# A change to a kernel

A Trainium2 kernel in raw Bass. Each change is traced through the code before it is run; then its result is given, and at the end why.

## The inputs

From the reference program:

~~~python
kernel_name = 'mk_conv_seq_d4_conv_nchw64_r4_4caf64'
~~~

The reference program's inputs, by name, type and shape:

~~~text
x: float32 [8, 16, 64, 64]
L0_conv_gn_w: float32 [16]
L0_conv_gn_b: float32 [16]
L0_conv_gate_w: float32 [16, 16]
L0_conv_gate_b: float32 [16]
L0_conv_upd_w: float32 [16, 16]
L0_conv_upd_b: float32 [16]
L1_conv_w1: float32 [96, 16]
L1_conv_g1: float32 [96]
L1_conv_b1: float32 [96]
L1_conv_m1: float32 [96]
L1_conv_v1: float32 [96]
L1_conv_wd: float32 [96, 1, 3, 3]
L1_conv_g2: float32 [96]
L1_conv_b2: float32 [96]
L1_conv_m2: float32 [96]
L1_conv_v2: float32 [96]
L1_conv_we: float32 [8, 16, 96]
L1_conv_g3: float32 [16]
L1_conv_b3: float32 [16]
L1_conv_m3: float32 [16]
L1_conv_v3: float32 [16]
L1_conv_wr: float32 [8, 16]
L1_conv_br: float32 [8]
L2_conv_w1: float32 [16, 16, 3, 3]
L2_conv_b1: float32 [16]
L2_conv_ow1: float32 [18, 16, 3, 3]
L2_conv_ob1: float32 [18]
L2_conv_g1: float32 [16]
L2_conv_be1: float32 [16]
L2_conv_w2: float32 [16, 16, 3, 3]
L2_conv_b2: float32 [16]
L2_conv_ow2: float32 [18, 16, 3, 3]
L2_conv_ob2: float32 [18]
L2_conv_g2: float32 [16]
L2_conv_be2: float32 [16]
L3_conv_centers1: float32 [16, 144]
L3_conv_gamma1: float32 [16]
L3_conv_beta1: float32 [16]
L3_conv_centers2: float32 [16, 144]
L3_conv_gamma2: float32 [16]
L3_conv_beta2: float32 [16]
~~~

## The kernel

This version passes the check below. Parts that the changes do not touch are left out, as marked.

~~~python
from contextlib import ExitStack
import numpy as np
import concourse.bass as bass
from concourse import mybir
F32 = mybir.dt.float32
I32 = mybir.dt.int32
BF16 = mybir.dt.bfloat16
ALU = mybir.AluOpType
ACT = mybir.ActivationFunctionType
AX = mybir.AxisListType
P = 128
B, C, H, W = 8, 16, 64, 64
N = H * W
CH = 512
NCH = N // CH
PIECE = N // 4
CR = CH // W
HID, NT = 96, B * 96 // P
Q = 32
NG3 = HID // Q
NGRP = B * NG3
E = 8
K = 9
PW = W + 2
# ... lines 25 to 33 left out
WB = [11, 11, 10]
NU = len(WB)
# ... lines 36 to 41 left out
TW = 22
# ... lines 43 to 49 left out
CHUNKS = [(8 * c + 1 if c else 0, min(8 * c + 9, H)) for c in range(NCHUNK)]
# ... lines 51 to 54 left out
REACH = 67
SPAN = REACH + 1
NG = 5
VEC = {}
for name, width in [("gn_w", 1), ("gn_b", 1), ("gate_b", 1), ("upd_b", 1), ("g3", 1), ("b3", 1), ("m3", 1),
# ... lines 60 to 79 stand in the diff
                    ("blkhot", BLK), ("steps", 2 * SPAN + 1), ("rows", BR), ("columns", W), ("ident_q", Q), ("ramp", W),
                    ("minus_q", 1), ("image4", 4), ("limit", 1), ("minus_limit", 1), ("mid", 1)]:
    CONST[name] = (sum(w for _, w in CONST.values()), width)
NCONST = sum(w for _, w in CONST.values())
def constants():
    c = np.zeros((P, NCONST), np.float32)
    p = np.arange(P)
    def put(name, value):
        o, w = CONST[name]
        c[:, o:o + w] = value
    put("ident", p[:, None] == p[None, :])
    put("same_image", p[:, None] // C == p[None, :] // C)
    put("same_channel", p[:, None] % C == p[None, :] % C)
    put("same_pair", p[:, None] // 2 == p[None, :] // 2)
    put("blkhot", p[:, None] % BLK == np.arange(BLK)[None, :])
# ... lines 95 to 112 left out
def build(nc, x, const, entries, vectors, weights, offset_weights, hidden_weights, out):
    with ExitStack() as ctx:
        SIZE = 53200
        arena = ctx.enter_context(nc.sbuf_tensor("arena", [P, SIZE], F32))
        taken = [0]
        def place(width, at=None):
            if at is None:
                at = taken[0]
                taken[0] += width
            assert at + width <= SIZE, (at, width)
            return at
        def ap(at, dims, p0=0, pn=P):
            return bass.AP(arena, at + p0 * SIZE, [[SIZE, pn]] + [list(d) for d in dims])
        def cols(at, n, p0=0, pn=P):
            return ap(at, [[1, n]], p0, pn)
        CON = place(NCONST)
        VE = place(NVEC)
        WR = place(NWREP)
        def con(name, i=0, n=None):
            o, w = CONST[name]
            return cols(CON + o + i, w if n is None else n)
# ... lines 134 to 151 stand in the diff
        assert 2 * K * Q <= (2 + NT) * P and K * 64 <= NGRP * Q and 2 * K * Q + K * 64 <= NT * K * Q
        BIG = taken[0]
        T_HID = [place(N) for _ in range(NT)]
        T_PAD = [place(PADN) for _ in range(4)]
        XIN = place(N)
        INS = ER * W
        GS = ER * TW
        RING = 3
# ... lines 160 to 162 left out
        assert (NB - 1) % 3 == 0
        G = IN_AT[2] + INK
        YA = G + RING * 3 * GS
        XA = YA + N
# ... lines 167 to 188 left out
        def ps(bank, off, n, pn=P):
            return psum[0:pn, bank, off:off + n]
# ... lines 191 to 194 left out
        def ap_ps(bank, dims, off=0):
            return bass.AP(psum, bank * CH + off, [[8 * CH, P]] + [list(d) for d in dims])
        def sem(name):
            return ctx.enter_context(nc.semaphore(name))
# ... lines 199 to 204 left out
        s_w0, s_hw, s_wo = sem("gate_weights_ready"), sem("hidden_weights_loaded"), sem("out_weights_ready")
        s_xr0, s_xr1 = [sem("pair_0_spread_0"), sem("pair_0_spread_1")], [sem("pair_1_spread_0"), sem("pair_1_spread_1")]
        s_xr2, s_xr3 = sem("pair_2_spread"), sem("pair_3_spread")
        s_dvd = sem("depthwise_halves_by_vector")
        s_woz = sem("out_weights_cleared")
        s_lz, s_gb, s_lb = sem("scan_resets_written"), sem("layer0_biases_ready"), sem("layer0_bias_products_ready")
        s_gate, s_upd = sem("gate_products_ready"), sem("update_products_ready")
# ... lines 212 to 218 stand in the diff
        s_c1 = sem("hidden_products_ready")
        s_relu = sem("hidden_chunks_written")
        s_clip = sem("hidden_halves_clipped")
        s_dw, s_dwa = sem("depthwise_products_ready"), sem("depthwise_relu_written")
        s_diag = sem("diagonals_ready")
# ... lines 224 to 227 left out
        s_wc, s_ws = sem("convolution_weights_loaded"), sem("sample_weights_loaded")
        s_ob = sem("offset_bias_ready")
# ... lines 230 to 256 left out
        HALF = N // 2
        HALF_ROWS = H // 2 + 2
        def dw_bank(step):
            return 0 if (len(TENSOR_HALVES) - 1 - step) % 2 == 0 else 4
        def blocks_before(step):
            return 2 + sum(len(blocks) for blocks in BLOCKS[:step])
# ... lines 263 to 273 stand in the diff
        NBV = 2 * NT + 1 + NG3
        BV = small(NBV)
        BT2 = small(NT)
        S3, B3 = small(1), small(1)
        WDS = small(NT * K)
        XS = small(1)
        FM = small(4 * 4 * 8)
        FMAX = small(8)
        OB = small(2)
        OBQ = small(4)
        COUNT = small(1)
        ENTRY = small(6)
        LAST = small(1)
        C2 = small(2)
        T0, T1, T2, T3, T4, T5 = T_HID
# ... lines 289 to 350 left out
        def _(sp):
# ... lines 352 to 355 left out
            sp.dma_start(cols(CON, NCONST), const).then_inc(s_const, 16)
            sp.dma_start(cols(VE, NVEC), vectors).then_inc(s_vec, 16)
            sp.dma_start(cols(WR, NWREP), weights).then_inc(s_wrep, 16)
            sp.dma_start(cols(W_HID, NT * P), hidden_weights).then_inc(s_hw, 16)
            sp.wait_ge(s_padz, 1)
            for first in (0, W + HALO):
                for r in range(2):
                    sp.dma_start(bass.AP(xt_d.tensor, (r * XQ + first) * 4 * H * C, [[H * C, 4 * HALO], [1, H * C]]),
                                 cols(T_PAD[3], H * C, 0, 4 * HALO)).then_inc(s_zp, 16)
            for pair in (0, 2):
                for ch in range(NCH):
                    sp.wait_ge(s_xsum, ch + 1)
                    sp.dma_start(cols(spread_pair(pair, ch // 4), CH, Q * (ch % 4), Q),
                                 cols(XIN + ch * CH, CH, Q * pair, Q)
                                 ).then_inc(s_xr0[ch // 4] if pair == 0 else s_xr2, 16)
# ... lines 371 to 378 left out
            def arrange_batch(L, n):
                sp.wait_ge(s_ds[min(SLOTS * n + SLOTS, H - 1) // BLK], 64 * (L + 1))
# ... lines 381 to 384 left out
                def taps(ky, at, step, row, rows):
                    for axis in range(2):
                        sp.dma_start(bass.AP(batch_d.tensor, (2 * n * ER + axis * in_rows(n)) * W + at,
                                             [[2 * NB * INS, B], [step, 3], [1, rows * W]]),
                                     bass.AP(off_d.tensor, (axis * B * KP + 3 * (ky + 1)) * N + row * W,
                                             [[KP * N, B], [N, 3], [1, rows * W]])).then_inc(s_ar[n % 4], 16)
# ... lines 391 to 403 left out
            sp.wait_ge(s_c1, NCH * NT)
# ... lines 405 to 436 left out
        def _(dve):
            v = nc.vector
            count = [0]
            def link(ins):
                count[0] += 1
                ins.then_inc(s_v, 1)
                dve.wait_ge(s_v, count[0])
# ... lines 444 to 464 left out
            for ch in range(NCH):
                if ch % 2 == 0:
                    dve.wait_ge(s_x[ch // 2], 16)
                ins = chunk_stats(XIN, ch)
            link(ins)
            channel_stats()
            dve.wait_ge(s_vec, 16)
            v.tensor_scalar(cols(BV, NT), vec("v1", 0, NT), EPS, None, ALU.add)
            v.tensor_scalar(cols(BV + NT, NT), vec("v2", 0, NT), EPS, None, ALU.add)
# ... lines 474 to 479 stand in the diff
                return v.tensor_tensor(ap(at, [[width, B], [1, width]]),
                                       ap(WR + WREP[name][0], [[0, B], [1, width]]),
                                       ap(CON + o, [[C, B], [0, width]]), ALU.mult)
            by_image(W_GATE, "gate", C).then_inc(s_w0, 1)
            by_image(W_UPD, "upd", C).then_inc(s_w0, 1)
            norm_coefficients(0, 2, vec("gn_w"), vec("gn_b"))
            dve.wait_ge(s_coef, 1)
            dve.wait_ge(s_w0, 2)
            v.tensor_scalar(cols(W_GATE_X, P), cols(W_GATE, P), cols(NC_, 1), None, ALU.mult).then_inc(s_w0, 1)
            v.tensor_scalar(cols(W_UPD_X, P), cols(W_UPD, P), cols(NC_, 1), None, ALU.mult).then_inc(s_w0, 1)
            dve.wait_ge(s_lb, 1)
            v.tensor_tensor(cols(UB, 1), ps(7, 1, 1), vec("upd_b"), ALU.add)
            link(v.tensor_tensor(cols(GB, 1), ps(7, 0, 1), vec("gate_b"), ALU.add))
# ... lines 493 to 498 left out
            link(v.tensor_tensor(cols(B2Q + NG3, NG3), cols(SD2, NG3), vec("g2q", 0, NG3), ALU.mult))
# ... lines 500 to 504 left out
            link(v.tensor_tensor(cols(B2Q, NG3), vec("b2q", 0, NG3), cols(B2Q, NG3), ALU.subtract))
# ... lines 506 to 508 left out
            v.tensor_tensor(ap(WDS, [[K, NT], [1, K]]), ap(VE + VEC["wd"][0], [[K, NT], [1, K]]),
                            ap(BN + 2 * NT, [[1, NT], [0, K]]), ALU.mult).then_inc(s_bnc, 1)
            dve.wait_ge(s_gb, 1)
            dve.wait_ge(s_lz, 1)
            for ch in range(NCH):
                at = ch * CH
                dve.wait_ge(s_g_act, ch + 1)
                dve.wait_ge(s_upd, ch + 1)
                v.scalar_tensor_tensor(cols(T0 + at, CH), ps(4 + ch % 4, 0, CH), cols(UB, 1), cols(T3 + at, CH),
                                       ALU.add, ALU.mult).then_inc(s_blend, 1)
                dve.wait_ge(s_blend, ch + 1)
                link(v.tensor_tensor_scan(cols(T4 + at, CH), cols(T1 + at, CH), cols(T0 + at, CH), 0.0, ALU.mult,
                                          ALU.add))
                ins = v.tensor_tensor(ap(T5 + ch * CR, [[1, CR], [H, W]]), ap(T3 + at, [[W, CR], [1, W]]),
                                      ap(T4 + at, [[W, CR], [1, W]]), ALU.mult)
            link(ins)
# ... lines 525 to 545 stand in the diff
                part = cols(T_PAD[t % 4] + first * PW, (end - first) * PW)
                v.tensor_scalar(part, part, 6.0, None, ALU.min).then_inc(s_clip, 1)
            def clip_depthwise(step):
                t, half = TENSOR_HALVES[step]
                dve.wait_ge(s_dwa, 4 * step + 4)
                part = cols(T_HID[t] + half * HALF, HALF)
                v.tensor_scalar(part, part, 6.0, None, ALU.min).then_inc(s_hid, 1)
            def depthwise(t, half, first, end):
                if first == 0:
                    dve.wait_ge(s_clip, 2 * t + 2)
                acc = ap(T_HID[t] + half * HALF, [[W, H // 2], [1, W]])
                for k in range(first, end):
                    tap = ap(T_PAD[t % 4] + (half * H // 2 + k // 3) * PW + k % 3, [[PW, H // 2], [1, W]])
                    weight = cols(WDS + t * K + k, 1)
                    if k == 0:
                        link(v.tensor_scalar(acc, tap, weight, cols(BT2 + t, 1), ALU.mult, ALU.add))
                    else:
                        link(v.scalar_tensor_tensor(acc, tap, weight, acc, ALU.mult, ALU.add))
                if end == K:
# ... lines 565 to 634 stand in the diff
            v.memset(ap(XA + 3 * XW - 2, [[XW, H], [1, 4]]), 0.0)
            link(v.memset(cols(XA + (H + 2) * XW + 2, XN - (H + 2) * XW - 2), 0.0))
            for ch in range(NCH):
                dve.wait_ge(s_projn, ch + 1)
                v.tensor_tensor(xa_rows(ch), ap(PROJ + (ch % 2) * CH, [[W, CR], [1, W]]),
                                ap(XIN + ch * CH, [[W, CR], [1, W]]), ALU.add).then_inc(s_xa, 1)
            def copy_columns(L, g_):
                dve.wait_ge(s_tp, 8 * L + g_ + 1)
                v.tensor_copy(ap(XT + 4 * g_ * C, [[C, 4], [H // 2 * C, B], [1, C]]),
                              ap_ps(g_, [[P, 4], [C, B], [1, C]])).then_inc(s_xtv, 1)
            def bound_offsets(L, m):
# ... lines 646 to 651 left out
                v.tensor_tensor(ap(d1, [[W, 4 * 8], [1, W]], 0, 64), ap(d1, [[W, 4 * 8], [1, W]], 0, 64),
                                ap(CON + CONST["ramp"][0], [[0, 4 * 8], [1, W]], 0, 64), ALU.add).then_inc(s_d1, 1)
            def reach(L, m):
# ... lines 655 to 657 left out
                if m == 3:
                    dve.wait_ge(s_red, 4 * (L + 1))
                    v.tensor_reduce(cols(FMAX, 8), ap(FM, [[1, 8], [8, 16]]), AX.X, ALU.max).then_inc(s_am, 1)
            def batch(L, n):
# ... lines 662 to 665 left out
                for u in range(NU):
                    unit = NU * n + u
                    part = lambda at: ap(at + u * TW, [[W, rows], [1, 2 * WB[u]]])
                    term = lambda d: ap(g_at(unit, d), [[TW, rows], [1, 2 * WB[u]]])
                    dve.wait_ge(s_nd, UNITS * L + unit + 1)
                    v.scalar_tensor_tensor(term(0), term(0), 0.0, part(tx), ALU.min, ALU.mult)
                    v.scalar_tensor_tensor(term(1), term(1), 1.0, part(tx), ALU.subtract, ALU.mult)
                    v.scalar_tensor_tensor(term(2), part(ty), 0.0, part(tx), ALU.min, ALU.mult).then_inc(s_g, 1)
                    if u == 1 and 1 <= n < NB - 1:
                        spread_windows(L, n + 1)
            def spread_windows(L, n):
                c, parts = window_rows(n)
                dve.wait_ge(s_zc[c % 2], 64 * (NCHUNK // 2 * L + c // 2 + 1))
                dve.wait_ge(s_un, UNITS * L + NU * max(n - 1, 0))
                for a, b in parts:
                    for i in range(2):
                        ins = spread_part(v, c, a, b, i)
                ins.then_inc(s_zv, 1)
# ... lines 684 to 700 left out
            def far_block(L):
# ... lines 702 to 727 left out
                v.tensor_tensor(ap(FW, [[C, B], [1, C]]),
                                ap(WR + WREP[f"cw{L}"][0] + kx * C + ky * (3 * C), [[0, B], [1, C]]),
                                ap(CON + CONST["same_image"][0], [[C, B], [0, C]]), ALU.mult).then_inc(s_rw, 1)
# ... lines 731 to 887 left out
        def _(act):
# ... lines 889 to 896 left out
            a.activation(cols(ROUT, 1), con("mid"), ACT.Sigmoid)
            act.wait_ge(s_gb, 1)
            for ch in range(NCH):
                act.wait_ge(s_gate, ch + 1)
                a.activation(cols(T3 + ch * CH, CH), ps(ch % 4, 0, CH), ACT.Sigmoid, bias=cols(GBN, 1), scale=-1.0)
                a.activation(ap(T1 + ch * CH + 1, [[W, CR], [1, W - 1]]), ap_ps(ch % 4, [[W, CR], [1, W - 1]], 1),
                             ACT.Sigmoid, bias=cols(GB, 1)).then_inc(s_g_act, 1)
            act.wait_ge(s_g_act, NCH)
            for ch in range(NCH):
                first = max(ch * CR, 1)
                many = ch * CR + CR - first
                ins = a.activation(ap(T2 + first, [[1, many], [H, W]]), ap(T3 + first * W, [[W, many], [1, W]]),
# ... lines 909 to 914 stand in the diff
                    act.wait_ge(s_zp, 64)
                if t >= 4:
                    act.wait_ge(s_dw, 4 + 4 * max(step for step, part in enumerate(TENSOR_HALVES) if part[0] == t - 4))
                    act.wait_ge(s_dvd, sum(part[0] <= t - 4 for part in VECTOR_HALVES))
                for i in range(4):
                    ch = 4 * half + i
                    act.wait_ge(s_c1, NCH * t + ch + 1)
                    a.activation(pad_rows(T_PAD[t % 4], ch * CR + 1, 1), ap_ps(bank + i, [[W, CR], [1, W]]),
                                 ACT.Relu, bias=cols(BN + NT + t, 1), scale=cols(BN + t, 1)).then_inc(s_relu, 1)
            def depthwise_relu(step):
# ... lines 925 to 940 stand in the diff
            for ch in range(NCH):
                act.wait_ge(s_proj, ch + 1)
                if ch >= 2:
                    act.wait_ge(s_xa, ch - 1)
                a.activation(cols(PROJ + (ch % 2) * CH, CH), ps((ch + 4) % 8, 0, CH), ACT.Identity, bias=cols(B3, 1),
                             scale=cols(S3, 1)).then_inc(s_projn, 1)
            def copy_columns(L, g_):
                act.wait_ge(s_tp, 8 * L + g_ + 1)
                a.activation(ap(XT + 4 * g_ * C, [[C, 4], [H // 2 * C, B], [1, C]]),
                             ap_ps(g_, [[P, 4], [C, B], [1, C]]), ACT.Copy).then_inc(s_xta, 1)
            def copy_offsets(L, m):
# ... lines 952 to 954 left out
                for i in range(4):
                    act.wait_ge(s_cv, 16 * L + 4 * m + i + 1)
                    a.activation(cols(RAW + m % 2 * NATS + i * CH, CH), ps(conv_bank(m) + i, 0, CH), ACT.Identity,
                                 bias=cols(OB + L, 1)).then_inc(s_cve, 1)
            def spread_windows(L, n):
                c, parts = window_rows(n)
                act.wait_ge(s_zc[c % 2], 64 * (NCHUNK // 2 * L + c // 2 + 1))
                act.wait_ge(s_un, UNITS * L + NU * max(n - 1, 0))
                for a, b in parts:
                    for i in (2, 3):
                        ins = nc.scalar.activation(*spread_views(c, a, b, i), ACT.Copy, scale=con("image4", i, 1))
                ins.then_inc(s_za, 1)
            def distances(L, n):
                act.wait_ge(s_in[n % 3], in_count(L, n))
                tx = cols(in_at(n, 0), in_rows(n) * W)
                a.activation(tx, tx, ACT.Abs, bias=con("minus_q")).then_inc(s_u, 1)
            def y_terms(L, unit):
                n, u = divmod(unit, NU)
                if unit >= RING:
                    act.wait_ge(s_un, UNITS * L + unit - RING + 1)
                part = ap(in_at(n, 1) + u * TW, [[W, in_rows(n)], [1, 2 * WB[u]]])
                term = lambda d: ap(g_at(unit, d), [[TW, in_rows(n)], [1, 2 * WB[u]]])
                a.activation(term(0), part, ACT.Copy, scale=-1.0)
                a.activation(term(1), part, ACT.Abs).then_inc(s_nd, 1)
            def copy_samples(L, unit):
                n, u = divmod(unit, NU)
                w, bank = WB[u], unit % 2 * 2
                act.wait_ge(s_un, UNITS * L + unit + 1)
# ... lines 983 to 992 left out
            def copy_rows(L, j):
# ... lines 994 to 996 left out
                for s in range(2):
                    for own, new in row_parts(4 + 2 * (j % 2) + s, s, rho, y, min(GR * j + GR + 1, H) - y):
                        ins = a.activation(own, new, ACT.Copy)
                ins.then_inc(s_yc, 1)
            act.wait_ge(s_ob, 1)
            for L in range(2):
                act.wait_ge(s_xa, NCH * (L + 1))
                copy_offsets(L, 0)
                for g_ in (0, 2, 4, 6):
                    copy_columns(L, g_)
# ... lines 1007 to 1017 stand in the diff
                act.wait_ge(s_xs[1], 64 * (L + 1))
                for unit in range(UNITS):
                    if unit == 2 * NU:
                        for m in range(4):
                            act.wait_ge(s_ds[m], 64 * (L + 1))
                        act.wait_ge(s_red, 4 * (L + 1))
                    copy_samples(L, unit)
                    n, u = divmod(unit, NU)
                    if unit + RING < UNITS:
                        y_terms(L, unit + RING)
                    if u == NU - 1 and n + 2 < NB:
                        distances(L, n + 2)
                        spread_windows(L, n + 2)
# ... lines 1031 to 1035 left out
                for ch in range(NCH):
                    a.activation(cols(YA + ch * CH, CH), cols(YA + ch * CH, CH), ACT.Relu, bias=cols(NC_ + 1, 1),
                                 scale=cols(NC_, 1)).then_inc(s_nrm, 1)
            for L in range(2):
# ... lines 1040 to 1059 left out
                if L == 0:
                    act.wait_ge(s_cz, 1)
                    for i in range(4):
                        a.activation(ap(XP3 + i * PAIRN + PW + 1, [[PW, REGION], [1, W]]),
                                     ap(D3 + 2 * i * CH, [[W, REGION], [1, W]]), ACT.Relu, bias=cols(NC_ + 1, 1),
                                     scale=cols(NC_, 1)).then_inc(s_x3, 1)
                else:
                    for ch in range(NCH):
                        act.wait_ge(s_fin, ch + 1)
                        a.activation(cols(OUT3 + ch * CH, CH), cols(D3 + ch * CH, CH), ACT.Relu,
                                     bias=cols(NC_ + 1, 1)).then_inc(s_res, 1)
        @block.tensor
        def _(pe):
            t_ = nc.tensor
            def group_sums(n, mask):
                pe.wait_ge(s_stat, n + 1)
                t_.matmul(ps(0, 0, 2), con(mask), cols(MV, 2), start=True, stop=True).then_inc(s_grp, 1)
# ... lines 1077 to 1081 left out
            t_.matmul(ps(7, 1, 1), cols(W_UPD, P), cols(NC_ + 1, 1), start=True, stop=True).then_inc(s_lb, 1)
            pe.wait_ge(s_w0, 4)
            for ch in range(NCH):
# ... lines 1085 to 1092 left out
                t_.matmul(ps(4 + ch % 4, 0, CH), cols(W_UPD_X, P), cols(XIN + ch * CH, CH), start=True,
                          stop=True).then_inc(s_upd, 1)
# ... lines 1095 to 1097 left out
            def first_hidden():
                for ch in range(NCH):
                    pe.wait_ge(s_xsum, ch + 1)
                    t_.matmul(ps(dw_bank(ch // 4) + ch % 4, 0, CH), cols(W_HID, P), cols(XIN + ch * CH, CH), start=True,
                              stop=True).then_inc(s_c1, 1)
            def hidden(t, half, bank):
# ... lines 1104 to 1110 left out
                for i in range(4):
                    for j in range(4):
                        pair = (4 * t + j) // (2 * NG3)
                        ins = t_.matmul(ps_q(j, bank + i), cols(W_HID + t * P + Q * j, Q, Q * i, Q),
                                        cols(spread_pair(pair, half), CH, Q * i, Q), start=True, stop=True)
# ... lines 1116 to 1122 stand in the diff
                    pe.wait_ge(s_dwa, 4 * (step - 1))
                if step >= 1:
                    pe.wait_ge(s_relu, 4 * blocks_before(step))
                pe.wait_ge(s_clip, 2 * t + half + 1)
                pending = list(BLOCKS[step])
                for k in range(K):
                    if k == FIRST_TAP:
                        if step >= 1:
# ... lines 1131 to 1139 stand in the diff
                            row = (4 * half + j) * CR + k // 3
                            ins = t_.matmul(ps_q(j, dw_bank(step) + i), cols(W_DIAG + (t * K + k) * Q, Q, Q * i, Q),
                                            ap(T_PAD[t % 4] + row * PW + k % 3, [[PW, CR], [1, W]], Q * i, Q),
                                            start=(k == 0), stop=(k == K - 1))
                            if k == K - 1 and j == 3:
                                ins.then_inc(s_dw, 1)
            def project(half):
                mine = [[n for n in range(2 * NG3 * pair, 2 * NG3 * (pair + 1)) if (n // 4, half) not in VECTOR_HALVES]
                        for pair in range(4)]
                wide = [(part, t, pair) for part, (t, pair, half_) in enumerate(WIDE) if half_ == half]
                for m in range(2 * NG3):
                    for j in range(4):
                        for pair in range(4):
                            n = 2 * NG3 * pair + m
                            if n not in mine[pair]:
                                continue
# ... lines 1156 to 1165 stand in the diff
                            ins = t_.matmul(ps_q(pair, 4 * (1 - half) + j), cols(W_WIDE + part * Q, Q),
                                            cols(T_HID[t] + half * HALF + j * CH, CH), start=False, stop=True)
                        ins.then_inc(s_proj, 1)
            first_hidden()
            pe.wait_ge(s_diag, NT)
            for step in range(len(TENSOR_HALVES)):
                depthwise(step)
            pe.wait_ge(s_wo, 1)
            for half in range(2):
                pe.wait_ge(s_hid, 1 + max(step for step, part in enumerate(TENSOR_HALVES) if part[1] == half))
# ... lines 1176 to 1178 left out
            for L in range(2):
# ... lines 1180 to 1198 left out
                def sample(unit):
                    n, u = divmod(unit, NU)
                    w, bank = WB[u], unit % 2 * 2
                    pe.wait_ge(s_g, UNITS * L + unit + 1)
# ... lines 1203 to 1205 left out
                    if unit >= 2:
                        pe.wait_ge(s_se, UNITS * L + unit - 1)
# ... lines 1208 to 1225 left out
                def contract(j, first=0, end=K):
# ... lines 1227 to 1232 left out
                    for k in range(first, end):
                        for r in range(2):
                            for s in range(2):
                                bank = 4 + 2 * (j % 2) + s
# ... lines 1237 to 1271 left out
                def far_block():
# ... lines 1273 to 1275 left out
                    for ax in range(2):
                        axis = 1 - ax
# ... lines 1278 to 1286 left out
                    t_.matmul(ps(1, 0, BPX), cols(FW, P), cols(FACC, BPX), start=True, stop=True).then_inc(s_rp, 1)
# ... lines 1288 to 1328 left out
            for L in range(2):
# ... lines 1330 to 1338 left out
                group_sums(3 + L, "same_channel")
        @block.gpsimd
        def _(pool):
            g = nc.gpsimd
            g.memset(ap(T1, [[W, H]]), 0.0)
            g.memset(ap(T2, [[H, W]]), 0.0).then_inc(s_lz, 1)
            for buf in T_PAD:
                whole = H * C // PW + 1 if buf == T_PAD[3] else 1
                g.memset(cols(buf, whole * PW + 1), 0.0)
                g.memset(ap(buf + (whole + 1) * PW - 1, [[PW, H - whole], [1, 2]]), 0.0)
                ins = g.memset(cols(buf + (PW - 1) * PW - 1, PW + 1), 0.0)
# ... lines 1350 to 1355 stand in the diff
                pool.wait_ge(s_xta, 4 * L + groups[0])
                pool.wait_ge(s_xtv, 4 * L + groups[1])
                for half in range(2):
                    for r in range(2):
                        g.dma_start(bass.AP(xt_d.tensor, ((r * XQ + HALO) * 4 * H + half * H // 2 + first) * C,
                                             [[4 * H * C, W], [H * C, 4], [1, (end - first) * C]]),
                                     ap(XT + r * 4 * H // 2 * C + first * C, [[H // 2 * C, 4], [1, (end - first) * C]],
                                        64 * half, 64)).then_inc(s_xs[part], 16)
            def load_windows(L, c):
# ... lines 1365 to 1370 left out
                for r in range(2):
                    for blk, many in ((0, NBK - 1), (NBK - 1, 1)):
                        g.dma_start(ap(ZC + c % 2 * ZCS + blk * ZCB, [[ZCB, many], [1, (end - first) * C]], 64 * r, 64),
                                     bass.AP(xt_d.tensor, ((r * XQ + X0[blk]) * 4 * H + first) * C,
                                             [[H * C, 4 * QW], [X0[1] * 4 * H * C, many], [1, (end - first) * C]])
# ... lines 1376 to 1384 left out
                                            [[0, QW // 2], [2 * NB * INS, 4], [1, 2 * in_rows(n) * W]])
                                    ).then_inc(s_in[n % 3], 16)
            for pair in (1, 3):
                for ch in range(NCH):
                    pool.wait_ge(s_xsum, ch + 1)
# ... lines 1390 to 1395 stand in the diff
                store_columns(L, 1)
                load_windows(L, 0)
                load_batch(L, 0)
                load_windows(L, 1)
                load_batch(L, 1)
# ... lines 1401 to 1408 left out
def layout(i):
    f = lambda a: np.ascontiguousarray(np.asarray(a), dtype=np.float32)
# ... lines 1411 to 1413 left out
    def vec(name, value):
        o, w = VEC[name]
        vectors[:, o:o + w] = value.reshape(P, w)
    def wrep(name, value):
        o, w = WREP[name]
        weights[:, o:o + w] = value.reshape(P, w)
    per_channel = lambda a: np.tile(f(a), B)
    for name, key in [("gn_w", "L0_conv_gn_w"), ("gn_b", "L0_conv_gn_b"), ("gate_b", "L0_conv_gate_b"),
# ... lines 1422 to 1425 left out
                      ("beta1", "L3_conv_beta2")]:
        vec(name, per_channel(i[key]))
    by_tile = lambda a: np.tile(f(a), (B,) + (1,) * (f(a).ndim - 1)).reshape(NT, P, -1).transpose(1, 0, 2)
    for name in ("g1", "b1", "m1", "v1", "g2", "b2", "m2", "v2"):
        vec(name, by_tile(i["L1_conv_" + name]))
# ... lines 1431 to 1437 stand in the diff
        ob[1, :, :, :K] = f(i[f"L2_conv_ob{n + 1}"]).reshape(K, 2)[:, 0]
        vec(f"ob{n}", ob)
# ... lines 1440 to 1448 stand in the diff
        w = f(i[f"L2_conv_w{n + 1}"]).reshape(C, C, K)
        samp = offset_weights[n, :, 2 * K * Q:].reshape(2, 4, C, K, 4, C)
        for axis in range(2):
            for b in range(2):
                conv[:, b, :, axis, :, b, :K] = ow[:, 1 - axis].transpose(1, 2, 0)
        for b in range(4):
            samp[:, b, :, :, b, :] = w.transpose(1, 2, 0)
        wrep(f"cw{n}", per_image(w.transpose(1, 2, 0).reshape(C, -1)))
        cen = f(i[f"L3_conv_centers{n + 1}"])
        wrep(f"dt{n}", per_image(cen.reshape(C, C, K).transpose(1, 2, 0).reshape(C, -1)))
        wrep(f"cn{n}", per_image(cen))
    w1 = f(i["L1_conv_w1"])
    hidden_weights = np.zeros((P, NT, 4, Q), np.float32)
    for t in range(NT):
# ... lines 1463 to 1480 left out
~~~

## The check

Each version is built for the chip and then run in the instruction-level simulator with its race detector on. The run must end, and the outputs must be finite and agree with the reference within bounds. A version can fail by a data race, a semaphore race, a deadlock, NaN or inf, wrong values, a read of memory that it has not written, or a refusal by the build. The simulator fills memory that was never written with NaN and refuses most reads of bytes that still belong to an earlier tile.

## Change 1, to the kernel above

~~~diff
--- before.py
+++ after.py
@@ -60,20 +60,20 @@
                     ("v3", 1), ("dg0", 1), ("dbe0", 1), ("db0", 1), ("dg1", 1), ("dbe1", 1), ("db1", 1),
                     ("gamma0", 1), ("beta0", 1), ("gamma1", 1), ("beta1", 1),
                     ("g1", NT), ("b1", NT), ("m1", NT), ("v1", NT), ("g2", NT), ("b2", NT), ("m2", NT),
-                    ("v2", NT), ("wd", NT * K), ("br", E), ("ob0", 1), ("ob1", 1), ("g2q", NG3), ("b2q", NG3),
+                    ("v2", NT), ("wd", NT * K), ("br", 1), ("ob0", 1), ("ob1", 1), ("g2q", NG3), ("b2q", NG3),
                     ("m2q", NG3), ("v2q", NG3)]:
     VEC[name] = (sum(w for _, w in VEC.values()), width)
 NVEC = sum(w for _, w in VEC.values())
 WREP = {}
-for name, width in [("gate", C), ("upd", C), ("wr", E),
+for name, width in [("gate", C), ("upd", C), ("wr", P),
                     ("cw0", K * C), ("cw1", K * C), ("dt0", K * C),
                     ("dt1", K * C), ("cn0", K * C), ("cn1", K * C), ("we", NG3 * E * C)]:
     WREP[name] = (sum(w for _, w in WREP.values()), width)
 NWREP = sum(w for _, w in WREP.values())
-TENSOR_HALVES = ((0, 0), (0, 1), (1, 0), (2, 0), (2, 1), (3, 0), (4, 0), (5, 0), (4, 1))
-VECTOR_HALVES = ((1, 1), (3, 1), (5, 1))
-BLOCKS = (((1, 0), (1, 1)), ((2, 0), (2, 1)), ((3, 0),), ((3, 1),), ((4, 0),), ((4, 1), (5, 0)), ((5, 1),), (), ())
-ROUTE_STEP = 2
+TENSOR_HALVES = ((0, 0), (1, 0), (1, 1), (2, 0), (3, 0), (4, 0), (4, 1), (5, 0), (5, 1))
+VECTOR_HALVES = ((0, 1), (2, 1), (3, 1))
+BLOCKS = (((1, 0), (1, 1)), ((2, 0), (2, 1)), ((3, 0), (3, 1)), ((4, 0), (4, 1)), ((5, 0), (5, 1)), (), (), (), ())
+ROUTE_STEP, MIX_STEP = 7, 8
 FIRST_TAP, SECOND_TAP = 3, 6
 CONST = {}
 for name, width in [("ident", P), ("same_image", P), ("same_channel", P), ("same_pair", P),
@@ -134,18 +134,18 @@
         def vec(name, i=0, n=1, pn=P):
             o, _ = VEC[name]
             return cols(VE + o + i, n, 0, pn)
-        SMALL = place(800)
+        SMALL = place(720)
         small_at = [SMALL]
         def small(n):
             small_at[0] += n
-            assert small_at[0] <= SMALL + 800
+            assert small_at[0] <= SMALL + 720
             return small_at[0] - n
         MATS = place(2 * P + NT * P + NGRP * Q + NT * K * Q)
         W_GATE, W_UPD, W_HID = MATS, MATS + P, MATS + 2 * P
         W_OUT = W_HID + NT * P
         W_WIDE = place(4 * Q)
         W_DIAG = W_OUT + NGRP * Q
-        W_XS, W_WR = W_GATE, W_UPD
+        W_XS, W_MIX = W_GATE, W_UPD
         W_GATE_X, W_UPD_X = W_DIAG, W_DIAG + P
         W_CONV = [MATS, W_DIAG]
         W_S64 = [W_OUT, W_DIAG + 2 * K * Q]
@@ -212,7 +212,8 @@
         s_g_act, s_blend = sem("gate_chunks_ready"), sem("update_chunks_ready")
         s_xsum, s_pool_w, s_route, s_rsig = (sem("layer0_ready"), sem("pooled_weights_ready"),
                                              sem("routing_logits_ready"), sem("routing_ready"))
-        s_rl = sem("routing_biased")
+        s_mixw, s_mix, s_wide = (sem("routing_spread_over_channels"), sem("mixed_weights_ready"),
+                                 sem("wide_weights_ready"))
         s_bn, s_bnstd = sem("bn_variance_ready"), sem("bn_deviation_ready")
         s_bnc = sem("bn_coefficients_ready")
         s_padz = sem("hidden_padding_cleared")
@@ -263,11 +264,12 @@
         XR = T_HID[4]
         WIDE = [(t, pair, half) for t, half in VECTOR_HALVES for pair in range(4)
                 if any(n // (2 * NG3) == pair for n in range(4 * t, 4 * t + 4))]
-        assert len(WIDE) == 4
+        assert len(WIDE) <= 4
         def spread_pair(pair, half):
             return XR + (2 * pair + half) * CH
         STAT, MV, GV, NC_ = small(6 * NCH), small(4), small(4), small(4)
-        ROUT, ROUTL = small(B * E), small(B * E)
+        ROUT = small(max(B, C))
+        XSP = small(NCH)
         BN = small(3 * NT)
         B2Q = small(2 * NG3)
         GB, GBN, UB = small(1), small(1), small(1)
@@ -474,6 +476,14 @@
             v.tensor_scalar(cols(BV + 2 * NT + 1, NG3), vec("v2q", 0, NG3), EPS, None, ALU.add)
             v.tensor_scalar(cols(BV + 2 * NT, 1), vec("v3"), EPS, None, ALU.add).then_inc(s_bn, 1)
             dve.wait_ge(s_const, 16)
+            for L in range(2):
+                ins = v.tensor_tensor(cols(OB + L, 1), vec(f"ob{L}"), con("mid"), ALU.add)
+            link(v.memset(cols(OBQ, 4), 0.0))
+            link(ins)
+            for axis in range(2):
+                ins = v.tensor_scalar(cols(OBQ + 2 * axis, 2, 64 * axis, 64), cols(OB, 2, 64 * axis, 64), 0.25, None,
+                                      ALU.mult)
+            ins.then_inc(s_ob, 1)
             dve.wait_ge(s_wrep, 16)
             def by_image(at, name, width):
                 o, _ = CONST["same_image"]
@@ -525,21 +535,9 @@
             dve.wait_ge(s_a, 1)
             link(v.tensor_tensor_scan(cols(T1, N), cols(T2, N), cols(T5, N), 0.0, ALU.mult, ALU.add))
             for ch in range(NCH):
-                v.tensor_tensor(ap(XIN + ch * CH, [[W, CR], [1, W]]), ap(XIN + ch * CH, [[W, CR], [1, W]]),
-                                ap(T1 + ch * CR, [[1, CR], [H, W]]), ALU.add).then_inc(s_xsum, 1)
-            dve.wait_ge(s_bnc, 1)
-            for L in range(2):
-                ins = v.tensor_tensor(cols(OB + L, 1), vec(f"ob{L}"), con("mid"), ALU.add)
-            link(ins)
-            link(v.memset(cols(OBQ, 4), 0.0))
-            for axis in range(2):
-                ins = v.tensor_scalar(cols(OBQ + 2 * axis, 2, 64 * axis, 64), cols(OB, 2, 64 * axis, 64), 0.25, None,
-                                      ALU.mult)
-            ins.then_inc(s_ob, 1)
-            for t in range(NT):
-                v.tensor_tensor(ap(W_DIAG + t * K * Q, [[Q, K], [1, Q]]),
-                                ap(CON + CONST["ident_q"][0], [[0, K], [1, Q]]),
-                                ap(WDS + t * K, [[1, K], [0, Q]]), ALU.mult).then_inc(s_diag, 1)
+                v.tensor_tensor_reduce(ap(XIN + ch * CH, [[W, CR], [1, W]]), ap(XIN + ch * CH, [[W, CR], [1, W]]),
+                                       ap(T1 + ch * CR, [[1, CR], [H, W]]), 1.0, 0.0, ALU.add, ALU.add,
+                                       cols(XSP + ch, 1)).then_inc(s_xsum, 1)
             def clip_hidden(t, half):
                 first, end = (0, HALF_ROWS) if half == 0 else (HALF_ROWS, PW)
                 dve.wait_ge(s_relu, NCH * t + (5 if half == 0 else NCH))
@@ -565,70 +563,48 @@
                     v.tensor_scalar(acc, acc, 0.0, 6.0, ALU.max, ALU.min).then_inc(s_dvd, 1)
             def pool_channels():
                 dve.wait_ge(s_xsum, NCH)
-                link(v.tensor_reduce(cols(XS, 1), cols(XIN, N), AX.X, ALU.add))
-                v.tensor_tensor(ap(W_WR, [[E, B], [1, E]]), ap(WR + WREP["wr"][0], [[0, B], [1, E]]),
-                                ap(CON + CONST["same_image"][0], [[C, B], [0, E]]), ALU.mult)
-                v.tensor_copy(cols(W_XS, P), ap(XS, [[0, P]])).then_inc(s_pool_w, 1)
-            def bias_route():
-                dve.wait_ge(s_route, 1)
-                v.scalar_tensor_tensor(ap(ROUTL, [[E, B], [1, E]]),
-                                       ap_ps(dw_bank(ROUTE_STEP + 1), [[E, B], [1, E]]), 1.0 / N,
-                                       ap(VE + VEC["br"][0], [[0, B], [1, E]]), ALU.mult, ALU.add).then_inc(s_rl, 1)
-            def mix_experts():
+                link(v.tensor_reduce(cols(XS, 1), cols(XSP, NCH), AX.X, ALU.add))
+                v.tensor_scalar(cols(W_XS, B), ap(CON + CONST["same_image"][0], [[C, B]]), cols(XS, 1), None,
+                                ALU.mult).then_inc(s_pool_w, 1)
+            def spread_routing():
                 dve.wait_ge(s_rsig, 1)
-                mixed = T_HID[5]
-                for g_ in range(NG3):
-                    ins = v.tensor_tensor(ap(mixed + g_ * B * E * C, [[E * C, B], [C, E], [1, C]]),
-                                          ap(WR + WREP["we"][0] + g_ * E * C, [[0, B], [C, E], [1, C]]),
-                                          ap(ROUT, [[E, B], [1, E], [0, C]]), ALU.mult)
-                link(ins)
-                dve.wait_ge(s_woz, 1)
-                for g_ in range(NG3):
-                    for odd in range(2):
-                        ins = v.tensor_reduce(ap(W_OUT + (NG3 * odd + g_) * Q + odd * C, [[2 * NG3 * Q, B // 2], [1, C]]),
-                                              ap(mixed + (g_ * B + odd) * E * C, [[2 * E * C, B // 2], [1, C], [C, E]]),
-                                              AX.X, ALU.add)
-                link(ins)
-                for part, n in [(part, n) for part, (t, pair, _) in enumerate(WIDE) for n in range(4 * t, 4 * t + 4)
-                                if n // (2 * NG3) == pair]:
-                    ins = v.tensor_copy(cols(W_WIDE + part * Q, Q, Q * (n % 4), Q), cols(W_OUT + n * Q, Q, Q * (n % 4), Q))
-                ins.then_inc(s_wo, 1)
+                v.tensor_tensor(ap(W_MIX, [[C, B], [1, C]]), ap(CON + CONST["same_channel"][0], [[0, B], [1, C]]),
+                                ap(ROUT, [[1, B], [0, C]]), ALU.mult).then_inc(s_mixw, 1)
             clip_hidden(0, 0)
             clip_hidden(0, 1)
             pool_channels()
+            depthwise(0, 1, 0, 3)
             clip_hidden(1, 0)
+            depthwise(0, 1, 3, 4)
             clip_hidden(1, 1)
-            depthwise(1, 1, 0, 2)
             clip_depthwise(0)
-            depthwise(1, 1, 2, 4)
+            depthwise(0, 1, 4, 8)
             clip_hidden(2, 0)
-            depthwise(1, 1, 4, 6)
+            depthwise(0, 1, 8, K)
+            clip_depthwise(1)
             clip_hidden(2, 1)
-            bias_route()
-            depthwise(1, 1, 6, 8)
-            clip_depthwise(1)
-            depthwise(1, 1, 8, K)
+            depthwise(2, 1, 0, 3)
+            clip_depthwise(2)
             clip_hidden(3, 0)
-            mix_experts()
-            clip_depthwise(2)
+            depthwise(2, 1, 3, 5)
             clip_hidden(3, 1)
+            depthwise(2, 1, 5, 6)
+            clip_depthwise(3)
+            clip_hidden(4, 0)
+            depthwise(2, 1, 6, 8)
+            clip_hidden(4, 1)
+            depthwise(2, 1, 8, K)
+            clip_depthwise(4)
+            clip_hidden(5, 0)
             depthwise(3, 1, 0, 2)
-            clip_depthwise(3)
+            clip_hidden(5, 1)
             depthwise(3, 1, 2, 4)
-            clip_hidden(4, 0)
-            depthwise(3, 1, 4, 6)
-            clip_depthwise(4)
-            depthwise(3, 1, 6, 8)
-            clip_hidden(4, 1)
-            depthwise(3, 1, 8, K)
-            clip_hidden(5, 0)
             clip_depthwise(5)
-            clip_hidden(5, 1)
-            depthwise(5, 1, 0, 3)
+            depthwise(3, 1, 4, 7)
             clip_depthwise(6)
-            depthwise(5, 1, 3, 7)
+            depthwise(3, 1, 7, K)
             clip_depthwise(7)
-            depthwise(5, 1, 7, K)
+            spread_routing()
             clip_depthwise(8)
             dve.wait_ge(s_dw, 4 * len(TENSOR_HALVES))
             v.memset(cols(XA, 2 * XW + 2), 0.0)
@@ -909,6 +885,12 @@
                                    ACT.Identity, bias=1.0, scale=-1.0)
             ins.then_inc(s_a, 1)
             act.wait_ge(s_bnc, 1)
+            act.wait_ge(s_upd, NCH)
+            for t in range(NT):
+                for k in range(K):
+                    ins = a.activation(cols(W_DIAG + (t * K + k) * Q, Q), con("ident_q"), ACT.Copy,
+                                       scale=cols(WDS + t * K + k, 1))
+                ins.then_inc(s_diag, 1)
             act.wait_ge(s_padz, 1)
             def hidden(t, half, bank):
                 if t == 3:
@@ -925,16 +907,23 @@
                 t, half = TENSOR_HALVES[step]
                 for i in range(4):
                     act.wait_ge(s_dw, 4 * step + i + 1)
-                    if t == NT - 1:
-                        act.wait_ge(s_wo, 1)
                     a.activation(cols(T_HID[t] + half * HALF + i * CH, CH), ps(dw_bank(step) + i, 0, CH), ACT.Relu,
                                  bias=cols(B2Q + (4 * t + i) % NG3, 1)).then_inc(s_dwa, 1)
             hidden(0, 0, dw_bank(0))
             hidden(0, 1, dw_bank(1))
             for step in range(len(TENSOR_HALVES)):
                 if step == ROUTE_STEP:
-                    act.wait_ge(s_rl, 1)
-                    a.activation(cols(ROUT, B * E), cols(ROUTL, B * E), ACT.Sigmoid).then_inc(s_rsig, 1)
+                    act.wait_ge(s_route, 1)
+                    a.activation(cols(ROUT, B), ps(dw_bank(step + 1), 0, B), ACT.Sigmoid, bias=vec("br"),
+                                 scale=1.0 / N).then_inc(s_rsig, 1)
+                if step == MIX_STEP:
+                    act.wait_ge(s_mix, 1)
+                    act.wait_ge(s_woz, 1)
+                    for odd in range(2):
+                        ins = a.activation(ap(W_OUT + odd * (NG3 * Q + C), [[2 * NG3 * Q, B // 2], [Q, NG3], [1, C]]),
+                                           ap_ps(dw_bank(step + 1), [[2 * C, B // 2], [P, NG3], [1, C]], odd * C),
+                                           ACT.Copy)
+                    ins.then_inc(s_wo, 1)
                 for t, half in BLOCKS[step]:
                     hidden(t, half, dw_bank(step + 1))
                 depthwise_relu(step)
@@ -1007,11 +996,10 @@
                 copy_offsets(L, 1)
                 copy_offsets(L, 2)
                 distances(L, 0)
-                for unit in range(RING - 1):
+                for unit in range(RING):
                     y_terms(L, unit)
+                spread_windows(L, 0)
                 copy_offsets(L, 3)
-                y_terms(L, RING - 1)
-                spread_windows(L, 0)
                 distances(L, 1)
                 spread_windows(L, 1)
                 act.wait_ge(s_xs[0], 64 * (L + 1))
@@ -1116,7 +1104,14 @@
                     ins.then_inc(s_c1, 1)
             def route(bank):
                 pe.wait_ge(s_pool_w, 1)
-                t_.matmul(ps(bank, 0, B * E), cols(W_XS, P), cols(W_WR, B * E), start=True, stop=True).then_inc(s_route, 1)
+                t_.matmul(ps(bank, 0, B), cols(WR + WREP["wr"][0], P), cols(W_XS, B), start=True,
+                          stop=True).then_inc(s_route, 1)
+            def mix_experts(bank):
+                pe.wait_ge(s_mixw, 1)
+                for g_ in range(NG3):
+                    ins = t_.matmul(ps(bank, g_ * P, P), cols(WR + WREP["we"][0] + g_ * P, P), cols(W_MIX, P),
+                                    start=True, stop=True)
+                ins.then_inc(s_mix, 1)
             def depthwise(step):
                 t, half = TENSOR_HALVES[step]
                 if step >= 2:
@@ -1131,9 +1126,10 @@
                             pe.wait_ge(s_dwa, 4 * step)
                         if step == ROUTE_STEP:
                             route(dw_bank(step + 1))
-                    if k == SECOND_TAP and step == ROUTE_STEP:
-                        pe.wait_ge(s_rl, 1)
-                    if pending and k == (SECOND_TAP if step == ROUTE_STEP or len(pending) < len(BLOCKS[step]) else FIRST_TAP):
+                    if k == SECOND_TAP and step == MIX_STEP:
+                        pe.wait_ge(s_rsig, 1)
+                        mix_experts(dw_bank(step + 1))
+                    if pending and k == (SECOND_TAP if len(pending) < len(BLOCKS[step]) else FIRST_TAP):
                         hidden(*pending.pop(0), dw_bank(step + 1))
                     for i in range(4):
                         for j in range(4):
@@ -1156,10 +1152,11 @@
                             t, i = divmod(n, 4)
                             ins = t_.matmul(ps_q(pair, 4 * (1 - half) + j), cols(W_OUT + n * Q, Q, Q * j, Q),
                                             cols(T_HID[t] + half * HALF + i * CH, CH, Q * j, Q), start=(n == mine[pair][0]),
-                                            stop=(not wide and m == 2 * NG3 - 1))
+                                            stop=(m == 2 * NG3 - 1 and pair not in [pair_ for _, _, pair_ in wide]))
                         if m == 2 * NG3 - 1 and not wide:
                             ins.then_inc(s_proj, 1)
                 if wide:
+                    pe.wait_ge(s_wide, 1)
                     pe.wait_ge(s_dvd, len(VECTOR_HALVES))
                     for j in range(4):
                         for part, t, pair in wide:
@@ -1350,6 +1347,13 @@
             ins.then_inc(s_padz, 1)
             g.memset(cols(W_WIDE, 4 * Q), 0.0)
             g.memset(cols(W_OUT, NGRP * Q), 0.0).then_inc(s_woz, 1)
+            def fill_wide_weights():
+                pool.wait_ge(s_wo, 1)
+                pool.wait_ge(s_woz, 1)
+                for part, n in [(part, n) for part, (t, pair, _) in enumerate(WIDE) for n in range(4 * t, 4 * t + 4)
+                                if n // (2 * NG3) == pair]:
+                    ins = g.tensor_copy(cols(W_WIDE + part * Q, Q, Q * (n % 4), Q), cols(W_OUT + n * Q, Q, Q * (n % 4), Q))
+                ins.then_inc(s_wide, 1)
             def store_columns(L, part):
                 first, end = ((0, 20), (20, 32))[part]
                 groups = (3, 2) if part == 0 else (4, 4)
@@ -1390,6 +1394,7 @@
                     g.dma_start(cols(spread_pair(pair, ch // 4), CH, Q * (ch % 4), Q),
                                 cols(XIN + ch * CH, CH, Q * pair, Q)
                                 ).then_inc(s_xr1[ch // 4] if pair == 1 else s_xr3, 16)
+            fill_wide_weights()
             pool.wait_ge(s_zp, 64)
             for L in range(2):
                 store_columns(L, 0)
@@ -1431,7 +1436,7 @@
     vec("wd", by_tile(f(i["L1_conv_wd"]).reshape(HID, K)))
     for name in ("g2", "b2", "m2", "v2"):
         vec(name + "q", np.tile(f(i["L1_conv_" + name]).reshape(NG3, Q).T, (P // Q, 1)))
-    vec("br", np.tile(f(i["L1_conv_br"]), (P, 1)))
+    vec("br", np.repeat(f(i["L1_conv_br"]), C))
     for n in (0, 1):
         ob = np.zeros((2, 2, 2, KP), np.float32)
         ob[0, :, :, :K] = f(i[f"L2_conv_ob{n + 1}"]).reshape(K, 2)[:, 1]
@@ -1440,9 +1445,8 @@
     per_image = lambda a: np.tile(f(a), (B, 1))
     wrep("gate", per_image(f(i["L0_conv_gate_w"]).T))
     wrep("upd", per_image(f(i["L0_conv_upd_w"]).T))
-    wrep("wr", per_image(f(i["L1_conv_wr"]).T))
-    wrep("we", np.tile(f(i["L1_conv_we"]).transpose(2, 0, 1).reshape(NG3, Q, E * C).transpose(1, 0, 2).reshape(Q, -1),
-                       (P // Q, 1)))
+    wrep("wr", np.repeat(per_image(f(i["L1_conv_wr"]).T), C, axis=1))
+    wrep("we", np.tile(f(i["L1_conv_we"]).reshape(E * C, NG3, 1, Q), (1, 1, P // Q, 1)))
     for n in (0, 1):
         ow = f(i[f"L2_conv_ow{n + 1}"]).reshape(K, 2, C, K)
         conv = offset_weights[n, :, :2 * K * Q].reshape(P // Q, 2, C, 2, K, 2, KP)
~~~

### Trace

1. The diff, in order.
 - `VEC["br"]` goes from 8 to 1, `WREP["wr"]` from 8 to 128. `TENSOR_HALVES`, `VECTOR_HALVES`, `BLOCKS`, `ROUTE_STEP` change and `MIX_STEP` is new.
 - `SMALL` goes from 800 to 720. `W_WR` is dropped and `W_MIX` = `W_UPD`.
 - `s_rl` is dropped; `s_mixw`, `s_mix`, `s_wide` are added.
 - `ROUT` shrinks, `ROUTL` is dropped, `XSP` is added.
 - The `OB`/`OBQ` block moves earlier. The residual add becomes `tensor_tensor_reduce` into `XSP`.
 - `W_DIAG` moves from Vector to Scalar.
 - Pooling, routing and mixing are rewritten; the Vector order of clips and depthwise taps changes.
 - Scalar drops the `s_wo` wait, applies the sigmoid from PSUM and copies the mix into `W_OUT`. `spread_windows(L, 0)` moves before `copy_offsets(L, 3)`.
 - Tensor gets a new `route`, `mix_experts` and a wait on `s_wide`. Pool fills `W_WIDE`. The host layout of `br`, `wr`, `we` changes.

2. Space. `SMALL` loses 80. Small allocations lose `ROUT` and `ROUTL` (64 + 64) and gain 16 + 8, so demand falls by 104 and fits if 800 did. The arena layout grows by 120 - 7 - 80 = 33 words. The full sum needs omitted lines. The growth is small.

3. Is the algebra of the routing right? `wr` column e*16+c holds the router row of e. `W_XS[p, b]` is `same_image` times the channel sum. The product at partition (e, c), column b is the logit; `scale=1.0 / N` and `br` repeated by C fit. `W_MIX[(e,c'), (b,c)]` is `same_channel` times `ROUT`. `we` has rows (e, c') and columns (g, replica, q), so the product gives mixed weights at g*128 + b*16 + c. The copy reads odd*16 + pair*32 + g*128 and writes (6*pair + 3*odd + g)*32 + odd*16, the old placement. Values agree.

4. Does Scalar overwrite `W_GATE_X`/`W_UPD_X` at `W_DIAG` too soon? It waits `s_upd` 8. Matmuls complete in program order, so the gate products are done too. `s_bnc` covers `WDS`. This closes.

5. Halves. `VECTOR_HALVES` is (0,1), (2,1), (3,1). `WIDE`: t=0 has n 0..3, pair 0; t=2 has n 8..11, pair 1; t=3 has n 12..15, pair 2. That is three entries, within `<= 4`. The unused pair 3 takes its `stop` from the new condition. `W_WIDE` is filled by Pool SBUF to SBUF after `s_wo` and `s_woz`, and Tensor waits `s_wide`; this is legal and ordered.

6. Bank use by step. `dw_bank(step)` is 0 when 8 - step is even: step 6 is 0, step 7 is 4, step 8 is 0, and `dw_bank(9)` is 4. `route` in step 7 writes `ps(0, 0, 8)`. It runs at k == 3 after `pe.wait_ge(s_dwa, 4 * step)` = 28, when the relu of step 6 has finished reading banks 0..3. The write of the logits is ordered.

7. Who orders the read of those logits? Scalar, in its loop at step 7, runs `act.wait_ge(s_route, 1)`, then `a.activation(cols(ROUT, B), ps(dw_bank(step + 1), 0, B), ACT.Sigmoid, ...)` with `s_rsig`, then `depthwise_relu(7)`. The read is of bank 0, columns 0..7.

8. Does Tensor wait for that read before it writes bank 0 again? Step 8 is half (5,1). Its entry waits are `s_dwa` 4 * 7 = 28, `s_relu` 4 * `blocks_before(8)` = 48, and `s_clip` 12. The 28th increment of `s_dwa` comes from `depthwise_relu(6)`, before the sigmoid in Scalar order. The 48 blocks of `s_relu` end in step 4. `s_clip` 12 comes from `clip_hidden(5, 1)`, before `spread_routing`. None follows `s_rsig`. At k == 0, i == 0, `ps_q(j, dw_bank(8) + 0)` writes bank 0, columns 0..511, with `start=True`.

9. Could a later wait cover it? `pe.wait_ge(s_dwa, 32)` stands at k == `FIRST_TAP` = 3 and `pe.wait_ge(s_rsig, 1)` at k == `SECOND_TAP` = 6, both after the k == 0 writes. The removed `pe.wait_ge(s_rl, 1)` stood inside the route step, before the hidden block or the next step used that bank. Step 7 now has an empty block list and no such wait. So the sigmoid's read and the k == 0 matmul are unordered. The Trainium skill, in its PSUM page, says that a TensorE write and a ScalarE read of one bank and quadrant at once collide, and that the hardware does not arbitrate.

10. Is the mix bank free? `mix_experts(4)` at step 8, k == 6, comes after `s_dwa` 32, so the relu of step 7 has read bank 4. Scalar reads it after `s_mix`. `project(0)` writes banks 4..7 later, behind `s_wo`, which follows the copy. This part holds.

11. Other reuse of `MATS`. `W_XS` and `W_MIX` lie at `W_GATE` and `W_UPD`, and `W_CONV[0]` is the same `MATS`. The sync queue waits `sp.wait_ge(s_c1, NCH * NT)` = 48. Formerly the last hidden block stood in step 6, after the route in step 2; now it stands in step 4, before the route in step 7 and the mix in step 8. If the convolution weights load there, they overwrite live operands. The loading lines are left out, so this stays a second suspicion only.

12. Deadlock check. Scalar at step 7 needs `s_route`, given in step 7 after `s_dwa` 28, already posted. At step 8 it needs `s_mix`, which needs `s_mixw`. Vector gets there after `clip_depthwise(7)`, needing `s_dwa` 32 from the preceding Scalar step. No cycle appears.

13. Weighing. Values, legality and progress hold in the printed code. The first failing place is the unguarded reuse of PSUM bank 0 between the routing sigmoid in step 7 and the first tap of step 8. It follows from the printed waits on any schedule, and the race detector should report it. A possible second race lies on `MATS`.

Verdict before the run: it fails with a data race (chance of passing: 4 in 100).

### Result

The version failed with a data race.

~~~text
RaceCondition: Single-core race (core 0)
READ(arena) without proper synchronization with prior op WRITE(arena) that updates convolution_weights_loaded to 16, but this READ only waited on convolution_weights_loaded >= 0. The prior op is SDMA packets on HWDGE queue of SP (qSPDynamicHW) engines 0,1,2,3,4,5,6,7,8,9,10,11,12,13,14,15 (#28 on engine 0).
Prior Instruction I-98 :  SP DMACopy wait:S[hidden_products_ready]>=48 out=[dt.float32@arena_set+3100:[[53200, 128], [1, 576]]] in=[dt.float32@in_offset_weights_set:[[1152, 128], [1, 576]]] queue=qSPDynamicHW mode=Copy oob_is_err=True cce_op=AluOpType.bypass single_packet=False ant_dge_precooked=True  update:S[convolution_weights_loaded]+=16
Current Instruction I-5437 :  PE Matmult wait:S[pooled_weights_ready]>=1 out=[dt.float32@psum_set:[[4096, 128], [1, 8]]] in=[dt.float32@arena_set+3100:[[53200, 128], [1, 8]], dt.float32@arena_set+1004:[[53200, 128], [1, 128]]] start_tensor_calc=True stop_tensor_calc=True tile_size=(128, 128) tile_position=(0, 0)  update:S[routing_logits_ready]++1
~~~

## Trying a fix

Step 11's suspicion is confirmed: I-98 loads 576 words at arena 3100 after hidden_products_ready 48, while I-5437 reads `W_XS` there. The load must follow `s_mix`, the last read of `W_XS` and `W_MIX`. Steps 8 and 9 show a PSUM race too: `s_rsig` must precede step 8.

~~~diff
--- before.py
+++ after.py
@@ -405,4 +405,5 @@
                     taps(1, KR * W, W, H - 1, 1)
             sp.wait_ge(s_c1, NCH * NT)
+            sp.wait_ge(s_mix, 1)
             sp.dma_start(cols(W_CONV[0], 2 * K * Q), offset_weights[0, :, 0:2 * K * Q]).then_inc(s_wc, 16)
             sp.wait_ge(s_proj, NCH)
@@ -1127,6 +1128,7 @@
                         if step == ROUTE_STEP:
                             route(dw_bank(step + 1))
+                    if k == SECOND_TAP and step == ROUTE_STEP:
+                        pe.wait_ge(s_rsig, 1)
                     if k == SECOND_TAP and step == MIX_STEP:
-                        pe.wait_ge(s_rsig, 1)
                         mix_experts(dw_bank(step + 1))
                     if pending and k == (SECOND_TAP if len(pending) < len(BLOCKS[step]) else FIRST_TAP):
~~~

The load now follows the mix products, and those follow the routing product in Tensor order. The sigmoid's read now precedes step 8's first write of bank 0. Scalar posts `s_rsig` before `depthwise_relu(7)`, so no cycle appears there. The sync queue waits longer; a left-out line on which Tensor depends before the mix would deadlock, which is unlikely. Space does not change. Left-out guards on `W_OUT` and `W_DIAG` remain the main risk. Chance of passing: 84 in 100.

The patched version passed the check.

The run bears out both waits taken together: no race, deadlock or wrong value was reported. Neither hunk ran alone, so the bank 0 wait is not proven by itself, and the patched version was not run on a chip. The patch cures the fault. It gives up loading `W_CONV[0]` before the mix, and holds taps 6 to 8 of step 7 for the sigmoid; a wait before k == 0 of step 8 would do. The forecast's "unlikely" was a guess at left-out lines.

## Why change 1 failed

The deciding rule is that an overwrite must be ordered after every earlier reader of the overwritten bytes, which here the wait in front of the load had to ensure; it comes from the code and the message. Before the change the route ran in step 2 and the last hidden block in step 6 of the same engine. The Trainium skill's TensorE page says that matmuls complete in program order, so the full count of hidden products followed the route's read. A chip could be harmed: nothing keeps the DMA away, so the router could multiply convolution weights, and Vector's later write of `W_MIX` could land on convolution weights already loaded.

The trace in hindsight. Right forecast, but by another cause first. The reported fault stands in step 11 as "a second suspicion only"; it rested on the left-out load lines, though `W_CONV`, the 48 wait and the moved blocks were printed, and the message confirms the load. Step 13 is false in "The first failing place is the unguarded reuse of PSUM bank 0": the route's own read in step 7, k == 3, comes before step 8, k == 0. Step 8 is false in "The 48 blocks of `s_relu`": there are 12 blocks, each with four increments, and it is the 48 increments that end in step 4.

The bank 0 fault of steps 7 to 9 follows from the code, but no run reported it or tested its wait alone. The patched version does not have it, since it waits `s_rsig` at k == 6 of step 7. Its pass also fits the findings of steps 3 and 12 on values and progress.

To carry over. When a schedule change moves a consumer later, or moves earlier the work whose count gates an overwrite, look up every buffer aliased with the consumer's operand and check that the overwrite is still ordered after that consumer's last read. Here a count of 48 hidden products no longer implied that the route had run.
